# A change to a kernel

A Trainium2 kernel in raw Bass. Each change is traced through the code before it is run; then its result is given, and at the end why.

## The inputs

From the reference program:

~~~python
kernel_name = 'mk_dlrm_tower_d1_rec_r8_b3a1e7'
~~~

The reference program's inputs, by name, type and shape:

~~~text
dense_ctx: float32 [512, 16]
ids: int32 [512, 26]
tbl_0: float32 [12500, 32]
tbl_1: float32 [1250, 32]
tbl_2: float32 [1250, 32]
tbl_3: float32 [1000, 32]
tbl_4: float32 [12500, 32]
tbl_5: float32 [1000, 32]
tbl_6: float32 [1250, 32]
tbl_7: float32 [1250, 32]
tbl_8: float32 [1000, 32]
tbl_9: float32 [12500, 32]
tbl_10: float32 [1000, 32]
tbl_11: float32 [12500, 32]
tbl_12: float32 [125000, 32]
tbl_13: float32 [1000, 32]
tbl_14: float32 [12500, 32]
tbl_15: float32 [125000, 32]
tbl_16: float32 [12500, 32]
tbl_17: float32 [1000, 32]
tbl_18: float32 [1000, 32]
tbl_19: float32 [125000, 32]
tbl_20: float32 [125000, 32]
tbl_21: float32 [12500, 32]
tbl_22: float32 [1000, 32]
tbl_23: float32 [125000, 32]
tbl_24: float32 [125000, 32]
tbl_25: float32 [12500, 32]
W_top1: float32 [272, 512]
b_top1: float32 [512]
W_top2: float32 [512, 256]
b_top2: float32 [256]
W_top3: float32 [256, 1]
L0_rec_W1: float32 [128, 26, 26]
L0_rec_b1: float32 [128]
L0_rec_W2: float32 [128, 128, 26]
L0_rec_b2: float32 [128]
~~~

## The kernel

This version passes the check below. Parts that the changes do not touch are left out, as marked.

~~~python
from contextlib import ExitStack
import concourse.bass as bass
from concourse import mybir
from concourse.alu_op_type import AluOpType as ALU
F32 = mybir.dt.float32
BF16 = mybir.dt.bfloat16
I32 = mybir.dt.int32
ACT = mybir.ActivationFunctionType
AX = mybir.AxisListType
P = 128
NF = 26
NH = NF // 2
K = 32
B = 512
G = B // P
NT = P // 4
PARTS = ((0, NH), (NH, NF - 2), (NF - 2, NF))
Q1 = (NH + 1) // 2
Q2 = NH - Q1
NIN = NH + Q1 * (Q1 - 1) // 2 + Q2 * (Q2 - 1) // 2
SGL = NIN
ONE = SGL + NH
HALF = 64
ACR = HALF
NX = Q1 * Q2
MC = ACR + NX
assert ONE + 2 == HALF
BLK = 8
ROWS = 64
NB = 2 * (NT // BLK)
XBLK = 8
TB = NB + NT // XBLK
LW = 2 * (HALF + NX)
L3_AT = 1
OH_AT = (3, 5)
WARM_CTX, WARM_T = 9, 14
RING = 4
MIX = NX + NH * NH
PR = NIN + NX + NIN + 1
PR_ACROSS, PR_OWN, PR_ONE = NIN, NIN + NX, PR - 1
GR = NH * NF + NH * NH
GCH = (127, 128, 126, 126)
GC = len(GCH)
GOFF = tuple(sum(GCH[:i]) for i in range(GC))
assert sum(GCH) == GR and GOFF[2] <= NH * NF and GCH[2] == GCH[3]
H = 128
CTX = 16
SLOTS = P // CTX
CTX_SLOTS = ("hi", "mid", "lo", None, "hi", "mid", "hi", None)
D1, D2 = 512, 256
OH = (3, 5, 8, 10, 13, 17, 18, 22)
OH_PAIRS = ((0, 13, 17), (0, 18, 22), (1, 3, 5), (1, 13, 17), (2, 3, 5), (2, 8, 10), (3, 3, 5), (3, 8, 10))
NP = len(OH_PAIRS)
OH_A = [i for i, f in enumerate(OH) if f < NH]
OH_B = [i for i, f in enumerate(OH) if f >= NH]
A_WHOLE = (0, 1, 2, 3)
R_ACT = (0, 1)
OH_FIRST, OH_FIRST_AT = 2, 18
T_AT = tuple(range(0, NB, 2)) + tuple(range(NB, TB))
OCT = 8
OR = 1000 // OCT
M1, M2 = D1 // P, D2 // P
def inner_pairs():
    at, out = NH, []
    for q_first, q_end in ((0, Q1), (Q1, NH)):
        for p in range(q_first, q_end - 1):
            n = q_end - 1 - p
            out.append((at, p, p + 1, n))
            at += n
    assert at == NIN
    return out
def build(nc, a, y):
    with ExitStack() as ctx:
        def sb(name, shape, dt=F32):
            return ctx.enter_context(nc.sbuf_tensor(name, shape, dt))
        def sem(name):
            return ctx.enter_context(nc.semaphore(name))
# ... lines 78 to 81 left out
        R = sb("r", [P, NT, 4, NF])
        t_in = sb("t_in", [P, NF, P])
        t_ac = sb("t_ac", [P, NH, P])
        gram = sb("gram", [P, GC, P])
        ident = sb("ident", [P, P])
        w1 = sb("w1", [P, NF, NF])
# ... lines 88 to 96 left out
        mix = sb("mix", [P, NF, MIX])
# ... lines 98 to 105 left out
        ctx_in = sb("ctx_in", [P, G, CTX])
        ctx_part = sb("ctx_part", [P, G, CTX], BF16)
        ctx_rest = [sb(f"ctx_rest{i}", [P, G, CTX]) for i in range(2)]
        ctx_x = sb("ctx_x", [P, G, SLOTS, CTX])
        ctx_t = sb("ctx_t", [P, G, P], BF16)
        wt1 = sb("wt1", [P, 2, D1])
        wt1c_in = t_in[:, 4:8, :].rearrange("p j b -> p (j b)")
        wt1c_mid = sb("wt1c_mid", [P, D1], BF16)
        wt1c_rest = [t_in[:, 0:4, :].rearrange("p j b -> p (j b)"), wt1c_in]
        wt1c = sb("wt1c", [P, D1], BF16)
        wt2 = sb("wt2", [P, M1, D2])
        z = sb("z", [P, 2, P])
        h1 = sb("h1", [P, M1, P])
        h2 = sb("h2", [P, M2, P])
        yrow = sb("yrow", [1, B])
        octet = sb("octet", [P, NP, 2, P], I32)
        onehot = octet[:, :, :, :].bitcast(F32)
        small_tbl = sb("small_tbl", [P, len(OH), OCT * K])
        place_in = sb("place_in", [P, NP, 2], I32)
        place = sb("place", [P, NP, 2])
        mask = sb("mask", [P, NP, 2, OCT])
        iota_p = sb("iota_p", [P, 1], I32)
        iota_pf = sb("iota_pf", [P, 1])
        iota_a = sb("iota_a", [P, OCT], I32)
        iota_af = sb("iota_af", [P, OCT])
        masked = ctx_x[:, :, :, :].rearrange("p g s c -> p (g s c)").rearrange("p (f a d) -> p f a d", f=2, a=OCT)
        gram_dram = nc.dram_tensor("gram_scratch", [GR, P], F32, kind="Internal").ap()
        ring = [ctx.enter_context(nc.psum_tensor(f"ring{i}", [P, 512], F32)) for i in range(RING)]
        sg = [ctx.enter_context(nc.psum_tensor(f"sg_{x}", [P, 512], F32)) for x in "ab"]
        sgt = [bank[:, 0:NT * NH].rearrange("p (t f) -> p t f", f=NH) for bank in sg]
        h1p = ctx.enter_context(nc.psum_tensor("h1p", [P, M1, P], F32))
        h2y = ctx.enter_context(nc.psum_tensor("h2y", [P, 4, P], F32))
# ... lines 138 to 141 left out
        w1_in = sem("w1_in")
        rows_in = sem("rows_in")
        ctx_loaded = sem("ctx_loaded")
# ... lines 145 to 148 left out
        ctx_split = sem("ctx_split")
# ... lines 150 to 157 left out
        gap_zeroed = sem("gap_zeroed")
# ... lines 159 to 163 left out
        t_out = sem("t_out")
# ... lines 165 to 167 left out
        z2_done = sem("z2_done")
        z1_done = sem("z1_done")
        z1_ready = sem("z1_ready")
        z2_ready = sem("z2_ready")
        h1_done = sem("h1_done")
        h1_ready = sem("h1_ready")
        h2_done = sem("h2_done")
        h2_ready = sem("h2_ready")
        y_done = sem("y_done")
        y_ready = sem("y_ready")
        y_out = sem("y_out")
        octet_first = sem("octet_first")
        octet_rest = sem("octet_rest")
        place_loaded = sem("place_loaded")
        small_a_in = sem("small_a_in")
        small_b_in = sem("small_b_in")
        iota_ready = sem("iota_ready")
        octet_step = sem("octet_step")
        onehot_ready = sem("onehot_ready")
        picked = sem("picked")
        masked_ready = sem("masked_ready")
        picked_out = sem("picked_out")
        kb_ready = sem("kb_ready")
        def cut(count, most):
            return [(j, min(most, count - j)) for j in range(0, count, most)]
        pre = [("ctx", 0, 0), ("small", 0, 0)]
        pre += [("mix", x, 1) for x in range(NF)]
        pre += [("wg", 0, 0)]
        EARLY = len(pre)
        pre += [("v_ac", j, n) for j, n in cut(NH, 4)]
        LATE = len(pre)
        pre += [("v_in", j, n) for j, n in cut(NH, 4)]
        LATER = len(pre)
        pre += [("v_in", NH + j, n) for j, n in cut(NH, 4)]
        at = {b: n for n, b in enumerate(pre)}
        turns = [("pre", n) for n in range(EARLY)] + [("t", n) for n in range(TB)]
        def picks(g):
            return [("oh", n) for n, pair in enumerate(OH_PAIRS) if pair[0] == g]
# ... lines 206 to 215 left out
        def bank_of(kind, n):
            return ring[turn_of[kind, n] % RING]
        def bank_free(kind, n):
            i = turn_of[kind, n] - RING
            if i < 0:
                return None
            old, m = turns[i]
            if old == "h1":
                return h1_ready, M1 * (m + 1)
            return {"pre": pre_out, "t": t_out, "z1": z1_ready, "oh": picked_out}[old], m + 1
        def h1_of(g):
            return [h1p[:, 0, :], h1p[:, 1, :]] + [bank_of("h1", g)[:, m * P:(m + 1) * P] for m in range(2)]
        def pick_bank(g, n):
            if g > 1:
                return bank_of("oh", n)[:, :]
            return [h1p, h2y, h1p, h1p][n][:, :, :].rearrange("p m b -> p (m b)")
        h1_tail = [bank[:, 0:P] for bank in ring if bank is not bank_of("z1", G - 1)] + [sg[0][:, 0:P]]
        MIX_OUT = [at[("mix", NH - 1, 1)] + 1, at[("mix", NF - 1, 1)] + 1]
        def picked_of(g, f):
            return any(pair[0] == g and f in pair[1:] for pair in OH_PAIRS)
        def rows_of(g, f0, f1):
            return sum(not picked_of(g, f) for f in range(f0, f1))
        def lc(c, col, n):
            o = c * HALF + col if col < HALF else 2 * HALF + c * NX + col - HALF
            return l[:, :, o:o + n]
        def vcol(c, js, col, n):
            if col < HALF:
                return vh_in[:, js, c * HALF + col:c * HALF + col + n]
            return vh_ac[:, js, c * HALF + col - HALF:c * HALF + col - HALF + n]
        block = ctx.enter_context(nc.Block())
        @block.sync
        def _(sp):
            sp.dma_start(idx[:, :, :], a["ids"].rearrange("(g p) f -> p g f", p=P)).then_inc(ids_in, 16)
            sp.dma_start(w2t[:, :, :], a["L0_rec_W2"]).then_inc(w2_in, 16)
            sp.dma_start(w1[:, :, :], a["L0_rec_W1"]).then_inc(w1_in, 16)
            sp.dma_start(octet[0:OR, 0:OH_FIRST, :, :], a["octet_ids"][:, 0:OH_FIRST, :, :]).then_inc(octet_first, 16)
            sp.dma_start(place_in[:, :, :], a["place_ids"]).then_inc(place_loaded, 16)
            def load_tables(half, done):
                for i in half:
                    sp.dma_start(small_tbl[0:OR, i, :], a[f"tbl_{OH[i]}"].rearrange("(r a) d -> r (a d)", a=OCT)).then_inc(done, 16)
            load_tables(OH_B, small_b_in)
            for s in range(SLOTS):
                sp.dma_start(wt1c_in[s * CTX:(s + 1) * CTX, :], a["W_top1"][2 * P:2 * P + CTX, :]).then_inc(wt1c_loaded, 16)
            sp.dma_start(octet[0:OR, OH_FIRST:NP, :, :], a["octet_ids"][:, OH_FIRST:NP, :, :]).then_inc(octet_rest, 16)
            load_tables(OH_A, small_a_in)
            sp.dma_start(wt1[:, :, :], a["W_top1"][0:2 * P, :].rearrange("(c p) n -> p c n", p=P)).then_inc(wt_in, 16)
            sp.dma_start(wt2[:, :, :], a["W_top2"].rearrange("(c p) n -> p c n", p=P)).then_inc(wt_in, 16)
            for g in range(G):
                sp.wait_ge(t_out, TB * g + NB)
                sp.dma_start(gram_dram[0:NH * NF, :].rearrange("(u v) b -> u v b", v=NF),
                             t_in[SGL:SGL + NH, :, :]).then_inc(gram_a_stored, 16)
                sp.dma_start(gram_dram[NH * NF:GR, :].rearrange("(u v) b -> u v b", v=NH),
                             t_in[HALF + SGL:HALF + SGL + NH, NH:NF, :]).then_inc(gram_b_stored, 16)
                sp.wait_ge(gram_a_stored, 16 * (g + 1))
                for i in range(2):
                    sp.dma_start(gram[0:GCH[i], i, :], gram_dram[GOFF[i]:GOFF[i] + GCH[i], :]).then_inc(gram_in, 16)
                sp.wait_ge(gram_b_stored, 16 * (g + 1))
                sp.dma_start(gram[0:GCH[2], 2:GC, :],
                             gram_dram[GOFF[2]:GR, :].rearrange("(c p) b -> p c b", c=2)).then_inc(gram_in, 16)
            sp.wait_ge(y_ready, G)
            sp.dma_start(y.rearrange("b o -> o b"), yrow[:, :]).then_inc(y_out, 16)
            sp.wait_ge(y_out, 16)
        @block.gpsimd
        def _(pool):
            pool.memset(ident[:, :], 0.0).then_inc(ident_step, 1)
            pool.wait_ge(ident_step, 1)
            pool.affine_select(out=ident[:, :], in_=ident[:, :], compare_op=ALU.not_equal, fill=1.0, base=0,
                               pattern=[[-1, P]], channel_multiplier=1).then_inc(ident_step, 1)
            pool.iota(iota_p[:, :], pattern=[[0, 1]], base=0, channel_multiplier=1).then_inc(iota_ready, 1)
            pool.iota(iota_a[:, :], pattern=[[1, OCT]], base=0, channel_multiplier=0).then_inc(iota_ready, 1)
            pool.wait_ge(ids_in, 16)
            for g in range(G):
                for f in range(NF):
                    if picked_of(g, f):
                        continue
                    part = [c for c, (f0, f1) in enumerate(PARTS) if f0 <= f < f1][0]
                    pool.indirect_dma_start(
                        out=emb[:, g, f * K:(f + 1) * K], out_offset=None, in_=a[f"tbl_{f}"][:, :],
                        in_offset=bass.IndirectOffsetOnAxis(ap=idx[:, g, f:f + 1], axis=0),
                    ).then_inc(gathered[g][part], 16)
        @block.vector
        def _(dve):
            dve.memset(ctx_x[:, :, :, :], 0.0).then_inc(ctx_split, 1)
            dve.memset(sample_of[:, :], 0.0).then_inc(sample_mask, 1)
            dve.wait_ge(sample_mask, 1)
# ... lines 301 to 303 left out
            for c in range(2):
                dve.memset(lc(c, ONE, 1), 1.0)
                dve.memset(lc(c, ONE + 1, 1), 0.0)
                dve.memset(vh_in[:, c * NH:(c + 1) * NH, c * HALF:(c + 1) * HALF], 0.0)
                dve.memset(vh_in[:, (1 - c) * NH:(2 - c) * NH, c * HALF + SGL:(c + 1) * HALF], 0.0)
            dve.memset(vh_ac[:, :, NX:HALF], 0.0)
            dve.memset(t_ac[P // 4:HALF, :, :], 0.0).then_inc(gap_zeroed, 1)
            dve.wait_ge(ctx_loaded, 16)
            x = ctx_in
            for n, part in enumerate(("hi", "mid", "lo")):
                dve.tensor_copy(ctx_part[:, :, :], x[:, :, :]).then_inc(ctx_split, 1)
                dve.wait_ge(ctx_split, 2 * n + 2)
                for s in range(SLOTS):
                    if CTX_SLOTS[s] == part:
                        last = dve.tensor_copy(ctx_x[:, :, s, :], ctx_part[:, :, :])
                if n < 2:
                    last = dve.tensor_tensor(ctx_rest[n][:, :, :], x[:, :, :], ctx_part[:, :, :], ALU.subtract)
                    x = ctx_rest[n]
                last.then_inc(ctx_split, 1)
                dve.wait_ge(ctx_split, 2 * n + 3)
            dve.memset(R[:, 0:NT // 2, :, :], 0.0)
            dve.wait_ge(w1_in, 16)
            dve.tensor_tensor(w1ab, w1[:, 0:NH, NH:NF], w1[:, NH:NF, 0:NH].rearrange("p v u -> p u v"), ALU.add)
            for c in range(2):
                o = c * NH
                last = dve.tensor_tensor(w1x[c].rearrange("p (u v) -> p u v", v=Q2), w1[:, o:o + Q1, o + Q1:o + NH],
                                         w1[:, o + Q1:o + NH, o:o + Q1].rearrange("p v u -> p u v"), ALU.add)
            last.then_inc(w1_ready, 1)
            dve.wait_ge(w1_ready, 1)
# ... lines 333 to 345 left out
                last = dve.tensor_copy(w1p[d][:, PR_OWN:PR_ONE], w1p[1 - d][:, 0:NIN])
            last.then_inc(w1_ready, 1)
            wga = w1g[:, 0:NH * NF].rearrange("p (u v) -> p u v", v=NF)
            dve.tensor_copy(wga[:, :, 0:NH], w1[:, 0:NH, 0:NH])
            dve.tensor_copy(wga[:, :, NH:NF], w1ab)
            dve.tensor_copy(w1g[:, NH * NF:GR].rearrange("p (u v) -> p u v", v=NH), w1[:, NH:NF, NH:NF]).then_inc(w1_ready, 1)
            def mixed(c, x0, x1, quarters):
                first, n = (0, NH * NH) if not quarters else (NH * NH, NX)
                if c == 0:
                    first = NX - first if not quarters else 0
                v = mix[:, c * NH + x0:c * NH + x1, first:first + n]
                return v.rearrange("p x (u v) -> p x u v", v=NH if not quarters else Q2)
            def own_squares(dst, x, first, n, width, by_row):
                flat = mix[:, :, :].rearrange("p x m -> p (x m)")
                others = dst.shape[1]
                step, j_step = (MIX + width, 1) if by_row else (MIX + 1, width)
                base = x * MIX + first
                whole = n if base + n * step <= NF * MIX else n - 1
                src = flat[:, base:base + whole * step].rearrange("p (q m) -> p q m", m=step)
                dve.tensor_copy(dst[:, :, 0:whole].rearrange("p j q -> p q j"), src[:, :, 0:(others - 1) * j_step + 1:j_step])
                if whole < n:
                    o = base + whole * step
                    dve.tensor_copy(dst[:, :, whole:n].rearrange("p j q -> p (q j)"), flat[:, o:o + (others - 1) * j_step + 1:j_step])
            def mixed_terms(c):
                dve.wait_ge(pre_out, MIX_OUT[c])
                def m(x, xn, u, un):
                    v = mixed(c, x, x + xn, False)
                    return v[:, :, u:u + un, :] if c == 0 else v[:, :, :, u:u + un].rearrange("p x j u -> p x u j")
                def sums(dst, x, xn, u, un):
                    return dve.tensor_tensor(dst, m(x, xn, u, un), m(u, un, x, xn).rearrange("p q x j -> p x q j"), ALU.add)
# ... lines 376 to 381 left out
            def add_unmixed(c):
                dve.wait_ge(pre_out, MIX_OUT[1])
                dve.wait_ge(vh_mixed, c + 1)
                js, w = slice((1 - c) * NH, (2 - c) * NH), prod[:, (1 - c) * NH:(2 - c) * NH, :]
                v, x = vcol(c, js, 0, NIN), vcol(c, slice(0, NH), ACR, NX)
                if c == 0:
                    dve.tensor_copy(vcol(c, js, ONE, 1), w[:, :, PR_ONE:PR])
                dve.tensor_tensor(v, v, w[:, :, 0:NIN], ALU.add)
                dve.tensor_tensor(x, x, w[:, :, PR_ACROSS:PR_OWN], ALU.add).then_inc(vh_ready, 1)
# ... lines 391 to 393 left out
                    def m(x, xn, u, un):
                        v = mixed(c, x, x + xn, True)
                        u -= x0
                        return v[:, :, u:u + un, :] if quarter == 0 else v[:, :, :, u:u + un].rearrange("p x j u -> p x u j")
# ... lines 398 to 404 left out
                dve.wait_ge(vh_mixed, 3 + c)
                js, w = slice(c * NH, (c + 1) * NH), prod[:, c * NH:(c + 1) * NH, :]
                v = vcol(c, js, 0, NIN)
                if c == 0:
                    dve.tensor_copy(vcol(c, js, ONE, 1), w[:, :, PR_ONE:PR])
                dve.tensor_tensor(v, v, w[:, :, PR_OWN:PR_ONE], ALU.add).then_inc(vh_ready, 1)
            def to_one_hot(n0, n1, step):
                dve.tensor_scalar(octet[0:OR, n0:n1, :, :], octet[0:OR, n0:n1, :, :], 3, None,
                                  ALU.logical_shift_right).then_inc(octet_step, 1)
                dve.wait_ge(octet_step, step)
                dve.tensor_scalar(onehot[0:OR, n0:n1, :, :], octet[0:OR, n0:n1, :, :], iota_pf[0:OR, 0:1], None,
                                  ALU.is_equal).then_inc(onehot_ready, 1)
            def one_hot():
                dve.wait_ge(iota_ready, 2)
                dve.tensor_copy(iota_pf[:, :], iota_p[:, :]).then_inc(octet_step, 1)
                dve.tensor_copy(iota_af[:, :], iota_a[:, :]).then_inc(octet_step, 1)
                dve.wait_ge(octet_first, 16)
                to_one_hot(0, OH_FIRST, 3)
                dve.wait_ge(place_loaded, 16)
                dve.tensor_scalar(place_in[:, :, :], place_in[:, :, :], OCT - 1, None, ALU.bitwise_and).then_inc(octet_step, 1)
                dve.wait_ge(octet_step, 4)
                dve.tensor_copy(place[:, :, :], place_in[:, :, :]).then_inc(octet_step, 1)
                dve.wait_ge(octet_step, 5)
                n = NP * 2
                dve.tensor_tensor(mask[:, :, :, :].rearrange("p g f a -> p (g f) a"),
                                  place[:, :, :].rearrange("p g f -> p (g f)").unsqueeze(2).to_broadcast([P, n, OCT]),
                                  iota_af[:, :].unsqueeze(1).to_broadcast([P, n, OCT]), ALU.is_equal).then_inc(octet_step, 1)
                dve.wait_ge(octet_step, 6)
            def one_hot_rest():
                dve.wait_ge(octet_rest, 16)
                to_one_hot(OH_FIRST, NP, 7)
            def pick(g, first=0, end=NP):
                for kind, n in picks(g)[first:end]:
                    dve.wait_ge(picked, n + 1)
                    src = pick_bank(g, n).rearrange("p (f a d) -> p f a d", f=2, a=OCT)
                    pair = mask[:, n, :, :].unsqueeze(3).to_broadcast([P, 2, OCT, K])
                    if n > 0:
                        dve.wait_ge(picked_out, n)
                    dve.tensor_tensor(masked, src, pair, ALU.mult).then_inc(masked_ready, 1)
                    dve.wait_ge(masked_ready, n + 1)
                    f0, f1 = OH_PAIRS[n][1:]
                    dst = emb[:, g, :].rearrange("p (f d) -> p f d", d=K)[:, f0:f1 + 1:f1 - f0, :]
                    dve.tensor_reduce(dst, masked.rearrange("p f a d -> p f d a"), AX.X, ALU.add).then_inc(picked_out, 1)
            def take_part(g, part):
                f0, f1 = PARTS[part]
                c = f0 // NH
                o = f0 - c * NH
                w = f1 - f0
                dve.wait_ge(gathered[g][part], 16 * rows_of(g, f0, f1))
                own = [n for kind, n in picks(g) if f0 <= OH_PAIRS[n][1] < f1]
                if own:
# ... lines 456 to 458 left out
                if g > 0 and part == 0:
                    dve.wait_ge(t_done, TB * (g - 1) + NB)
                dve.wait_ge(singles, 3 * g + part + 1)
                dve.tensor_copy(lc(c, SGL + o, w), sgt[c][:, :, o:o + w]).then_inc(singles_out, 1)
            def fill_r(g, part):
                if g > 0 and part == 0:
                    dve.wait_ge(t_done, TB * g)
                if g in R_ACT:
                    return
# ... lines 468 to 473 left out
                dve.tensor_tensor(R[:, :, :, f0:f1], sgt[c][:, :, o:o + w].unsqueeze(2).to_broadcast(form),
                                  sample_of[:, :].unsqueeze(1).unsqueeze(3).to_broadcast(form), ALU.mult).then_inc(r_ready, 1)
            def squares(c):
                return dve.tensor_tensor(lc(c, 0, NH), sgt[c], lc(c, SGL, NH), ALU.mult)
            def products(c, runs):
                for col, p, q, n in runs:
                    last = dve.tensor_tensor(lc(c, col, n), sgt[c][:, :, q:q + n],
                                             lc(c, SGL + p, 1).to_broadcast([P, NT, n]), ALU.mult)
                return last
            inner = inner_pairs()
            across = [(ACR + p * Q2, p, Q1, Q2) for p in range(Q1)]
            def build_a(g):
                take_part(g, 0)
                dve.wait_ge(singles_out, 3 * g + 1)
                squares(0)
                products(0, inner).then_inc(pairs, 1)
                fill_r(g, 0)
                if g in A_WHOLE:
                    products(0, across).then_inc(pairs, 1)
            def build_b(g):
                take_part(g, 1)
                fill_r(g, 1)
                dve.wait_ge(singles_out, 3 * g + 2)
                products(1, inner[:Q1 - 1])
                take_part(g, 2)
                dve.wait_ge(singles_out, 3 * g + 3)
                squares(1)
                products(1, inner[Q1 - 1:]).then_inc(pairs, 1)
                fill_r(g, 2)
                if g not in A_WHOLE:
                    products(0, across).then_inc(pairs, 1)
                products(1, across).then_inc(pairs, 1)
            def split_wt1c():
                mid, lo = slice(P // 2, 3 * P // 4), slice(3 * P // 4, P)
                low = slice(P // 2, P)
                dve.wait_ge(wt1c_loaded, 16 * SLOTS)
                dve.tensor_copy(wt1c[:, :], wt1c_in[:, :]).then_inc(wt1c_split, 1)
                dve.wait_ge(wt1c_split, 1)
                dve.tensor_tensor(wt1c_rest[0][low, :], wt1c_in[low, :], wt1c[low, :], ALU.subtract).then_inc(wt1c_split, 1)
                dve.wait_ge(wt1c_split, 2)
                dve.tensor_copy(wt1c[mid, :], wt1c_rest[0][mid, :])
                dve.tensor_copy(wt1c_mid[lo, :], wt1c_rest[0][lo, :]).then_inc(wt1c_split, 1)
                dve.wait_ge(wt1c_split, 3)
                dve.tensor_tensor(wt1c_rest[1][lo, :], wt1c_rest[0][lo, :], wt1c_mid[lo, :], ALU.subtract).then_inc(wt1c_split, 1)
                dve.wait_ge(wt1c_split, 4)
                dve.tensor_copy(wt1c[lo, :], wt1c_rest[1][lo, :]).then_inc(wt1c_split, 1)
            dve.memset(R[:, NT // 2:NT, :, :], 0.0).then_inc(zeroed, 1)
            one_hot()
            split_wt1c()
            one_hot_rest()
            build_a(0)
            pick(0)
            build_b(0)
            mixed_terms(0)
            add_unmixed(0)
            mixed_terms(1)
# ... lines 530 to 541 left out
        def _(pe):
            def keep_warm(count, bank, free=None):
                if free:
                    pe.wait_ge(*free)
                for _ in range(count):
                    pe.matmul(bank[:, 0:P], ident[:, :], ident[:, :], start=True, stop=True)
            def prepare(n):
                kind, c, m = pre[n]
                ps = bank_of("pre", n)
                if bank_free("pre", n):
                    pe.wait_ge(*bank_free("pre", n))
                if kind == "small":
                    pe.wait_ge(rows_in, 16 * 5)
                    last = pe.transpose(ps[:, 0:10], rows[:, :], ident[0:10, 0:10])
                elif kind == "ctx":
                    keep_warm(WARM_CTX, h1p[:, 0, :])
                    pe.wait_ge(ctx_split, 7)
                    for g in range(G):
                        last = pe.transpose(ps[:, g * P:(g + 1) * P], ctx_x[:, g, :, :].rearrange("p s c -> p (s c)"), ident[:, :])
                elif kind == "mix":
                    if c == 0:
                        pe.wait_ge(w1_ready, 3)
                        pe.wait_ge(pre_out, at[("small", 0, 0)] + 1)
                        pe.wait_ge(w2_in, 16)
                    last = pe.matmul(ps[:, 0:PR + MIX], w2t[:, c, :], w1_of[c // NH], start=True, stop=True)
                elif kind == "wg":
                    pe.wait_ge(w1_ready, 4)
                    for i in range(GC):
                        w = GCH[i]
                        last = pe.transpose(ps[0:w, i * H:(i + 1) * H], w1g[:, GOFF[i]:GOFF[i] + w], ident[:, :])
                else:
                    if kind == "v_ac":
                        pe.wait_ge(vh_ready, 2)
                    else:
                        pe.wait_ge(vh_ready, 3 if c < NH else 4)
                    v = {"v_ac": vh_ac, "v_in": vh_in}[kind]
                    for i in range(m):
                        last = pe.transpose(ps[0:v.shape[2], i * H:(i + 1) * H], v[:, c + i, :], ident[:, :])
                last.then_inc(pre_done, 1)
            def t_block(g, n, first):
# ... lines 582 to 584 left out
                elif n == NB:
                    pe.wait_ge(pairs, 4 * (g + 1))
                pe.wait_ge(*bank_free("t", TB * g + n))
                ps = bank_of("t", TB * g + n)
                if n < NB:
                    pe.wait_ge(*bank_free("t", TB * g + n + 1))
                    banks = [ps, bank_of("t", TB * g + n + 1)]
                    for i in range(BLK):
# ... lines 593 to 602 left out
                for i in range(XBLK):
                    t = (n - NB) * XBLK + i
                    s = slice(i * 4 * NH, (i + 1) * 4 * NH)
                    pe.matmul(ps[0:NX, s], l[:, t, P:P + NX], R[:, t, :, NH:NF], start=True, stop=True)
                    last = pe.matmul(ps[HALF:HALF + NX, s], l[:, t, P + NX:LW], R[:, t, :, 0:NH], start=True, stop=True)
                last.then_inc(t_done, 1)
            def look_up(g, first=0, end=NP):
                for kind, n in picks(g)[first:end]:
                    if n == 0:
                        pe.wait_ge(onehot_ready, 1)
                        pe.wait_ge(small_b_in, 16 * len(OH_B))
                    if n == OH_FIRST:
                        pe.wait_ge(onehot_ready, 2)
                        pe.wait_ge(small_a_in, 16 * len(OH_A))
                    if g == 1:
                        pe.wait_ge(picked_out, n)
                    if g > 1:
                        pe.wait_ge(*bank_free("oh", n))
                    ps = pick_bank(g, n)
                    for i in range(2):
                        f = OH.index(OH_PAIRS[n][1 + i])
                        last = pe.matmul(ps[:, i * OCT * K:(i + 1) * OCT * K], onehot[0:OR, n, i, :],
                                         small_tbl[0:OR, f, :], start=True, stop=True)
                    last.then_inc(picked, 1)
            def gram_part(g):
                pe.wait_ge(gram_in, 48 * (g + 1))
                pe.wait_ge(*bank_free("z1", g))
                for i in range(GC):
                    w = GCH[i]
                    last = pe.matmul(bank_of("z1", g)[:, 0:P], wg[0:w, i, :], gram[0:w, i, :], start=(i == 0), stop=(i == GC - 1))
                last.then_inc(z1_done, 1)
            def z_group(g, first, tail=False):
                def inner(j0, j1, start=False, stop=False):
                    for j in range(j0, j1):
                        last = pe.matmul(z2p, v_in[:, j, :], t_in[:, j, :], start=(start and j == j0), stop=(stop and j == j1 - 1))
                    return last
                def across(start=False, stop=False):
                    for j in range(NH):
                        last = pe.matmul(z2p, v_ac[0:MC, j, :], t_ac[0:MC, j, :], start=(start and j == 0), stop=(stop and j == NH - 1))
                    return last
                if first:
                    pe.wait_ge(t_out, TB * (g + 1))
                    pe.wait_ge(pre_out, LATE)
                    across(start=True)
                    for n in range(LATER, len(pre)):
                        prepare(n)
                    pe.wait_ge(pre_out, LATER)
                    inner(0, NH)
                    gram_part(g)
                    look_up(1, 1)
                    pe.wait_ge(pre_out, len(pre))
                    inner(NH, NF, stop=True).then_inc(z2_done, 1)
                    return
                pe.wait_ge(t_out, TB * g + NB)
                inner(0, NF, start=True)
                if not tail:
                    gram_part(g)
                    pe.wait_ge(t_out, TB * (g + 1))
                    across(stop=True).then_inc(z2_done, 1)
                    return
                pe.wait_ge(t_out, TB * (g + 1))
                across(stop=True).then_inc(z2_done, 1)
                gram_part(g)
                pe.wait_ge(z2_ready, g + 1)
                for m in range(M1):
                    pe.matmul(h1_tail[m], wt1c[:, m * P:(m + 1) * P], ctx_t[:, g, :], start=True, stop=False)
                    pe.matmul(h1_tail[m], wt1[:, 1, m * P:(m + 1) * P], z[:, 1, :], start=False, stop=False)
                pe.wait_ge(z1_ready, g + 1)
                for m in range(M1):
                    pe.matmul(h1_tail[m], wt1[:, 0, m * P:(m + 1) * P], z[:, 0, :],
                              start=False, stop=True).then_inc(h1_done, 1)
            def layer1(g):
                out = h1_of(g)
                def begin(m):
                    s = slice(m * P, (m + 1) * P)
                    pe.matmul(out[m], wt1c[:, s], ctx_t[:, g, :], start=True, stop=False)
                    pe.matmul(out[m], wt1[:, 0, s], z[:, 0, :], start=False, stop=False)
                def close(m):
                    return pe.matmul(out[m], wt1[:, 1, m * P:(m + 1) * P], z[:, 1, :], start=False, stop=True)
                pe.wait_ge(z1_ready, g + 1)
                pe.wait_ge(*bank_free("h1", g))
                begin(0)
                begin(2)
                pe.wait_ge(z2_ready, g + 1)
                close(0)
                begin(1)
                close(1).then_inc(h1_done, 1)
                close(2)
                begin(3)
                close(3).then_inc(h1_done, 1)
            def layer2(g, out, tail=False):
                for m in range(M2):
                    for kc in range(M1):
                        if m == 0:
                            pe.wait_ge(h1_ready, M1 * g + kc + 1)
                        last = pe.matmul(out[m], wt2[:, kc, m * P:(m + 1) * P], h1[:, kc, :],
                                         start=(kc == 0), stop=(kc == M1 - 1))
                    if tail or m == M2 - 1:
                        last.then_inc(h2_done, 1)
            def layer3(g, out, tail=False):
                if not tail:
                    pe.wait_ge(h2_ready, M2 * (g + 1))
                for kc in range(M2):
                    if tail:
                        pe.wait_ge(h2_ready, M2 * g + kc + 1)
                    last = pe.matmul(out, cols[:, 6 + kc:7 + kc], h2[:, kc, :], start=(kc == 0), stop=(kc == M2 - 1))
                last.then_inc(y_done, 1)
# ... lines 710 to 720 left out
            z_group(0, True)
            pe.wait_ge(picked_out, OH_FIRST + len(picks(1)))
            pe.wait_ge(wt_in, 32)
            pe.wait_ge(wt1c_split, 5)
# ... lines 725 to 746 left out
        def _(act):
            act.dma_start(ctx_in[:, :, :], a["dense_ctx"].rearrange("(g p) c -> p g c", p=P)).then_inc(ctx_loaded, 16)
            act.dma_start(rows[0:4, :], a["b_top1"].rearrange("(r n) -> r n", n=P)).then_inc(rows_in, 16)
            act.dma_start(rows[4:6, :], a["b_top2"].rearrange("(r n) -> r n", n=P)).then_inc(rows_in, 16)
# ... lines 751 to 753 left out
            def take_out(n):
# ... lines 755 to 776 left out
                last.then_inc(pre_out, 1)
            def fill_r(g, part):
                f0, f1 = PARTS[part]
                c = f0 // NH
                o, w = f0 - c * NH, f1 - f0
                act.wait_ge(zeroed, 1)
                act.wait_ge(singles_out, 3 * g + part + 1)
                for q in range(4):
                    s = slice(K * q, K * (q + 1))
                    last = act.copy(R[s, :, q, f0:f1], lc(c, SGL + o, w)[s, :, :])
                last.then_inc(r_ready, 1)
# ... lines 788 to 793 left out
            def copy_block(g, n):
                act.wait_ge(t_done, TB * g + n + 1)
                ps = bank_of("t", TB * g + n)
                if n < NB:
                    h, t0 = n % 2, n // 2 * BLK
                    act.copy(t_in[:, :, :].rearrange("p j (t q) -> p j t q", q=4)[:, :, t0:t0 + BLK, 2 * h:2 * h + 2],
                             ps[:, 0:BLK * 2 * NF].rearrange("p (t q j) -> p j t q", q=2, j=NF)).then_inc(t_out, 1)
                else:
                    if g == 0 and n == NB:
                        act.wait_ge(gap_zeroed, 1)
                    src = ps[:, 0:XBLK * 4 * NH].rearrange("p (x j) -> p j x", j=NH)
                    s = slice((n - NB) * 4 * XBLK, (n - NB + 1) * 4 * XBLK)
                    act.copy(t_ac[0:NX, :, s], src[0:NX, :, :])
                    act.copy(t_ac[HALF:HALF + NX, :, s], src[HALF:HALF + NX, :, :]).then_inc(t_out, 1)
            def z_copy(g, order):
                done, ready = (z1_done, z2_done), (z1_ready, z2_ready)
                for i in order:
                    act.wait_ge(done[i], g + 1)
                    src = z2p if i else bank_of("z1", g)[:, 0:P]
                    act.activation(z[:, i, :], src, ACT.Identity, bias=kb[:, i:i + 1]).then_inc(ready[i], 1)
            def relu1(g):
                for m in range(M1):
                    act.wait_ge(h1_done, 2 * g + m // 2 + 1)
                    act.activation(h1[:, m, :], h1_of(g)[m], ACT.Relu, bias=cols[:, m:m + 1]).then_inc(h1_ready, 1)
            def relu2(g):
                act.wait_ge(h2_done, g + 1)
                for m in range(M2):
                    act.activation(h2[:, m, :], h2p[m], ACT.Relu, bias=cols[:, 4 + m:5 + m]).then_inc(h2_ready, 1)
            def y_copy(g, src):
                act.wait_ge(y_done, g + 1)
                yg = yrow[:, g * P:(g + 1) * P]
                act.copy(yg.rearrange("o (q t) -> o t q", q=4), src.rearrange("o (t q) -> o t q", q=4)).then_inc(y_ready, 1)
# ... lines 826 to 833 left out
            def group(g):
                if g in R_ACT:
                    fill_r(g, 1)
                relu1(g - 1)
                if g in R_ACT:
                    fill_r(g, 2)
                relu2(g - 1)
                for n in range(TB):
                    copy_block(g, n)
                    if n == L3_AT:
                        y_copy(g - 1, yp)
            for g in range(1, G - 1):
                group(g)
                z_copy(g, (0, 1))
            group(G - 1)
            z_copy(G - 1, (1, 0))
            for m in range(M1):
                act.wait_ge(h1_done, 2 * (G - 1) + m + 1)
                act.activation(h1[:, m, :], h1_tail[m], ACT.Relu, bias=cols[:, m:m + 1]).then_inc(h1_ready, 1)
            for m in range(M2):
# ... lines 854 to 856 left out
_INS = (["dense_ctx", "ids"] + [f"tbl_{f}" for f in range(NF)]
        + ["W_top1", "b_top1", "W_top2", "b_top2", "W_top3", "L0_rec_W1", "L0_rec_b1", "L0_rec_W2", "L0_rec_b2", "octet_ids", "place_ids"])
def kernel(**inputs):
    import numpy as _np
    import concourse.bacc as _bacc
    from concourse import mybir as _mybir
    from concourse.bass_utils import run_bass_kernel_spmd as _run
    inputs = dict(inputs)
    ids = _np.asarray(inputs["ids"])
    picked = _np.stack([[ids[g * P:(g + 1) * P, f] for f in pair] for g, *pair in OH_PAIRS])
    inputs["octet_ids"] = _np.broadcast_to(picked, (OR,) + picked.shape)
    inputs["place_ids"] = _np.transpose(picked, (2, 0, 1))
    nc = _bacc.Bacc("TRN2", target_bir_lowering=False, num_devices=1)
    arrays, args = {}, {}
    for name in _INS:
        x = inputs[name] if name != "L0_rec_W2" else _np.transpose(_np.asarray(inputs[name]), (1, 2, 0))
        x = _np.ascontiguousarray(x)
        arrays[f"in_{name}"] = x
        args[name] = nc.dram_tensor(f"in_{name}", x.shape, _mybir.dt.from_np(x.dtype), kind="ExternalInput").ap()
    y = nc.dram_tensor("out_y", (B, 1), _mybir.dt.float32, kind="ExternalOutput").ap()
# ... lines 877 to 880 left out
~~~

## The check

Each version is built for the chip and then run in the instruction-level simulator with its race detector on. The run must end, and the outputs must be finite and agree with the reference within bounds. A version can fail by a data race, a semaphore race, a deadlock, NaN or inf, wrong values, a read of memory that it has not written, or a refusal by the build. The simulator fills memory that was never written with NaN and refuses most reads of bytes that still belong to an earlier tile.

## Change 1, to the kernel above

~~~diff
--- before.py
+++ after.py
@@ -55,7 +55,7 @@
 OH_B = [i for i, f in enumerate(OH) if f >= NH]
 A_WHOLE = (0, 1, 2, 3)
 R_ACT = (0, 1)
-OH_FIRST, OH_FIRST_AT = 2, 18
+OH_FIRST, OH_FIRST_AT, CTX_AT = 2, 18, 9
 T_AT = tuple(range(0, NB, 2)) + tuple(range(NB, TB))
 OCT = 8
 OR = 1000 // OCT
@@ -118,8 +118,9 @@
         h1 = sb("h1", [P, M1, P])
         h2 = sb("h2", [P, M2, P])
         yrow = sb("yrow", [1, B])
-        octet = sb("octet", [P, NP, 2, P], I32)
-        onehot = octet[:, :, :, :].bitcast(F32)
+        onehot = sb("onehot", [P, NP, 2, P])
+        id_rows = t_in[0:NP, 10:12, :].rearrange("p j b -> p (j b)").bitcast(I32)
+        octet_rows = t_in[0:NP, 12:14, :].rearrange("p j b -> p (j b)")
         small_tbl = sb("small_tbl", [P, len(OH), OCT * K])
         place_in = sb("place_in", [P, NP, 2], I32)
         place = sb("place", [P, NP, 2])
@@ -176,8 +177,8 @@
         y_done = sem("y_done")
         y_ready = sem("y_ready")
         y_out = sem("y_out")
-        octet_first = sem("octet_first")
-        octet_rest = sem("octet_rest")
+        octet_loaded = sem("octet_loaded")
+        octet_spread = sem("octet_spread")
         place_loaded = sem("place_loaded")
         small_a_in = sem("small_a_in")
         small_b_in = sem("small_b_in")
@@ -190,8 +191,8 @@
         kb_ready = sem("kb_ready")
         def cut(count, most):
             return [(j, min(most, count - j)) for j in range(0, count, most)]
-        pre = [("ctx", 0, 0), ("small", 0, 0)]
-        pre += [("mix", x, 1) for x in range(NF)]
+        pre = [("small", 0, 0)]
+        pre += [("mix", x, 1) for x in range(CTX_AT)] + [("ctx", 0, 0)] + [("mix", x, 1) for x in range(CTX_AT, NF)]
         pre += [("wg", 0, 0)]
         EARLY = len(pre)
         pre += [("v_ac", j, n) for j, n in cut(NH, 4)]
@@ -231,6 +232,10 @@
             return [h1p, h2y, h1p, h1p][n][:, :, :].rearrange("p m b -> p (m b)")
         h1_tail = [bank[:, 0:P] for bank in ring if bank is not bank_of("z1", G - 1)] + [sg[0][:, 0:P]]
         MIX_OUT = [at[("mix", NH - 1, 1)] + 1, at[("mix", NF - 1, 1)] + 1]
+        def spread_bank(i):
+            if i in (2, 3):
+                return (h1p, h2y)[i - 2][:, :, :].rearrange("p m b -> p (m b)")
+            return sg[i % 4][:, :]
         def picked_of(g, f):
             return any(pair[0] == g and f in pair[1:] for pair in OH_PAIRS)
         def rows_of(g, f0, f1):
@@ -246,17 +251,16 @@
         @block.sync
         def _(sp):
             sp.dma_start(idx[:, :, :], a["ids"].rearrange("(g p) f -> p g f", p=P)).then_inc(ids_in, 16)
+            sp.dma_start(id_rows, a["octet_ids"]).then_inc(octet_loaded, 16)
+            sp.dma_start(w1[:, :, :], a["L0_rec_W1"]).then_inc(w1_in, 16)
             sp.dma_start(w2t[:, :, :], a["L0_rec_W2"]).then_inc(w2_in, 16)
-            sp.dma_start(w1[:, :, :], a["L0_rec_W1"]).then_inc(w1_in, 16)
-            sp.dma_start(octet[0:OR, 0:OH_FIRST, :, :], a["octet_ids"][:, 0:OH_FIRST, :, :]).then_inc(octet_first, 16)
-            sp.dma_start(place_in[:, :, :], a["place_ids"]).then_inc(place_loaded, 16)
             def load_tables(half, done):
                 for i in half:
                     sp.dma_start(small_tbl[0:OR, i, :], a[f"tbl_{OH[i]}"].rearrange("(r a) d -> r (a d)", a=OCT)).then_inc(done, 16)
+            sp.dma_start(place_in[:, :, :], a["place_ids"]).then_inc(place_loaded, 16)
             load_tables(OH_B, small_b_in)
             for s in range(SLOTS):
                 sp.dma_start(wt1c_in[s * CTX:(s + 1) * CTX, :], a["W_top1"][2 * P:2 * P + CTX, :]).then_inc(wt1c_loaded, 16)
-            sp.dma_start(octet[0:OR, OH_FIRST:NP, :, :], a["octet_ids"][:, OH_FIRST:NP, :, :]).then_inc(octet_rest, 16)
             load_tables(OH_A, small_a_in)
             sp.dma_start(wt1[:, :, :], a["W_top1"][0:2 * P, :].rearrange("(c p) n -> p c n", p=P)).then_inc(wt_in, 16)
             sp.dma_start(wt2[:, :, :], a["W_top2"].rearrange("(c p) n -> p c n", p=P)).then_inc(wt_in, 16)
@@ -307,21 +311,13 @@
                 dve.memset(vh_in[:, c * NH:(c + 1) * NH, c * HALF:(c + 1) * HALF], 0.0)
                 dve.memset(vh_in[:, (1 - c) * NH:(2 - c) * NH, c * HALF + SGL:(c + 1) * HALF], 0.0)
             dve.memset(vh_ac[:, :, NX:HALF], 0.0)
-            dve.memset(t_ac[P // 4:HALF, :, :], 0.0).then_inc(gap_zeroed, 1)
-            dve.wait_ge(ctx_loaded, 16)
-            x = ctx_in
-            for n, part in enumerate(("hi", "mid", "lo")):
-                dve.tensor_copy(ctx_part[:, :, :], x[:, :, :]).then_inc(ctx_split, 1)
-                dve.wait_ge(ctx_split, 2 * n + 2)
-                for s in range(SLOTS):
-                    if CTX_SLOTS[s] == part:
-                        last = dve.tensor_copy(ctx_x[:, :, s, :], ctx_part[:, :, :])
-                if n < 2:
-                    last = dve.tensor_tensor(ctx_rest[n][:, :, :], x[:, :, :], ctx_part[:, :, :], ALU.subtract)
-                    x = ctx_rest[n]
-                last.then_inc(ctx_split, 1)
-                dve.wait_ge(ctx_split, 2 * n + 3)
-            dve.memset(R[:, 0:NT // 2, :, :], 0.0)
+            dve.wait_ge(iota_ready, 2)
+            dve.tensor_copy(iota_pf[:, :], iota_p[:, :]).then_inc(octet_step, 1)
+            dve.tensor_copy(iota_af[:, :], iota_a[:, :]).then_inc(octet_step, 1)
+            dve.wait_ge(octet_loaded, 16)
+            dve.tensor_scalar(id_rows, id_rows, 3, None, ALU.logical_shift_right).then_inc(octet_step, 1)
+            dve.wait_ge(octet_step, 3)
+            dve.tensor_copy(octet_rows, id_rows).then_inc(octet_step, 1)
             dve.wait_ge(w1_in, 16)
             dve.tensor_tensor(w1ab, w1[:, 0:NH, NH:NF], w1[:, NH:NF, 0:NH].rearrange("p v u -> p u v"), ALU.add)
             for c in range(2):
@@ -349,6 +345,21 @@
             dve.tensor_copy(wga[:, :, 0:NH], w1[:, 0:NH, 0:NH])
             dve.tensor_copy(wga[:, :, NH:NF], w1ab)
             dve.tensor_copy(w1g[:, NH * NF:GR].rearrange("p (u v) -> p u v", v=NH), w1[:, NH:NF, NH:NF]).then_inc(w1_ready, 1)
+            dve.wait_ge(ctx_loaded, 16)
+            x = ctx_in
+            for n, part in enumerate(("hi", "mid", "lo")):
+                dve.tensor_copy(ctx_part[:, :, :], x[:, :, :]).then_inc(ctx_split, 1)
+                dve.wait_ge(ctx_split, 2 * n + 2)
+                for s in range(SLOTS):
+                    if CTX_SLOTS[s] == part:
+                        last = dve.tensor_copy(ctx_x[:, :, s, :], ctx_part[:, :, :])
+                if n < 2:
+                    last = dve.tensor_tensor(ctx_rest[n][:, :, :], x[:, :, :], ctx_part[:, :, :], ALU.subtract)
+                    x = ctx_rest[n]
+                last.then_inc(ctx_split, 1)
+                dve.wait_ge(ctx_split, 2 * n + 3)
+            dve.memset(t_ac[P // 4:HALF, :, :], 0.0).then_inc(gap_zeroed, 1)
+            dve.memset(R[:, 0:NT // 2, :, :], 0.0)
             def mixed(c, x0, x1, quarters):
                 first, n = (0, NH * NH) if not quarters else (NH * NH, NX)
                 if c == 0:
@@ -408,31 +419,24 @@
                 if c == 0:
                     dve.tensor_copy(vcol(c, js, ONE, 1), w[:, :, PR_ONE:PR])
                 dve.tensor_tensor(v, v, w[:, :, PR_OWN:PR_ONE], ALU.add).then_inc(vh_ready, 1)
-            def to_one_hot(n0, n1, step):
-                dve.tensor_scalar(octet[0:OR, n0:n1, :, :], octet[0:OR, n0:n1, :, :], 3, None,
-                                  ALU.logical_shift_right).then_inc(octet_step, 1)
-                dve.wait_ge(octet_step, step)
-                dve.tensor_scalar(onehot[0:OR, n0:n1, :, :], octet[0:OR, n0:n1, :, :], iota_pf[0:OR, 0:1], None,
-                                  ALU.is_equal).then_inc(onehot_ready, 1)
+            def to_one_hot(i):
+                n0, n1 = 2 * i, min(2 * i + 2, NP)
+                dve.wait_ge(octet_spread, i + 1)
+                dve.tensor_scalar(onehot[0:OR, n0:n1, :, :].rearrange("p n f b -> p (n f b)"), spread_bank(i)[0:OR, 0:(n1 - n0) * 2 * P],
+                                  iota_pf[0:OR, 0:1], None, ALU.is_equal).then_inc(onehot_ready, 1)
             def one_hot():
-                dve.wait_ge(iota_ready, 2)
-                dve.tensor_copy(iota_pf[:, :], iota_p[:, :]).then_inc(octet_step, 1)
-                dve.tensor_copy(iota_af[:, :], iota_a[:, :]).then_inc(octet_step, 1)
-                dve.wait_ge(octet_first, 16)
-                to_one_hot(0, OH_FIRST, 3)
+                for i in range(4):
+                    to_one_hot(i)
                 dve.wait_ge(place_loaded, 16)
                 dve.tensor_scalar(place_in[:, :, :], place_in[:, :, :], OCT - 1, None, ALU.bitwise_and).then_inc(octet_step, 1)
-                dve.wait_ge(octet_step, 4)
+                dve.wait_ge(octet_step, 5)
                 dve.tensor_copy(place[:, :, :], place_in[:, :, :]).then_inc(octet_step, 1)
-                dve.wait_ge(octet_step, 5)
+                dve.wait_ge(octet_step, 6)
                 n = NP * 2
                 dve.tensor_tensor(mask[:, :, :, :].rearrange("p g f a -> p (g f) a"),
                                   place[:, :, :].rearrange("p g f -> p (g f)").unsqueeze(2).to_broadcast([P, n, OCT]),
                                   iota_af[:, :].unsqueeze(1).to_broadcast([P, n, OCT]), ALU.is_equal).then_inc(octet_step, 1)
-                dve.wait_ge(octet_step, 6)
-            def one_hot_rest():
-                dve.wait_ge(octet_rest, 16)
-                to_one_hot(OH_FIRST, NP, 7)
+                dve.wait_ge(octet_step, 7)
             def pick(g, first=0, end=NP):
                 for kind, n in picks(g)[first:end]:
                     dve.wait_ge(picked, n + 1)
@@ -520,7 +524,6 @@
             dve.memset(R[:, NT // 2:NT, :, :], 0.0).then_inc(zeroed, 1)
             one_hot()
             split_wt1c()
-            one_hot_rest()
             build_a(0)
             pick(0)
             build_b(0)
@@ -551,10 +554,11 @@
                 if bank_free("pre", n):
                     pe.wait_ge(*bank_free("pre", n))
                 if kind == "small":
+                    for i in range(4):
+                        spread(i)
                     pe.wait_ge(rows_in, 16 * 5)
                     last = pe.transpose(ps[:, 0:10], rows[:, :], ident[0:10, 0:10])
                 elif kind == "ctx":
-                    keep_warm(WARM_CTX, h1p[:, 0, :])
                     pe.wait_ge(ctx_split, 7)
                     for g in range(G):
                         last = pe.transpose(ps[:, g * P:(g + 1) * P], ctx_x[:, g, :, :].rearrange("p s c -> p (s c)"), ident[:, :])
@@ -606,13 +610,22 @@
                     pe.matmul(ps[0:NX, s], l[:, t, P:P + NX], R[:, t, :, NH:NF], start=True, stop=True)
                     last = pe.matmul(ps[HALF:HALF + NX, s], l[:, t, P + NX:LW], R[:, t, :, 0:NH], start=True, stop=True)
                 last.then_inc(t_done, 1)
+            def spread(i):
+                pe.wait_ge(octet_step, 4)
+                if i == 4:
+                    pe.wait_ge(onehot_ready, 1)
+                for n in range(2 * i, min(2 * i + 2, NP)):
+                    o = n % 2 * 2 * P
+                    last = pe.matmul(spread_bank(i)[0:OR, o:o + 2 * P], ident[0:NP, n:n + 1].to_broadcast([NP, OR]), octet_rows,
+                                     start=True, stop=True)
+                last.then_inc(octet_spread, 1)
             def look_up(g, first=0, end=NP):
                 for kind, n in picks(g)[first:end]:
                     if n == 0:
                         pe.wait_ge(onehot_ready, 1)
                         pe.wait_ge(small_b_in, 16 * len(OH_B))
                     if n == OH_FIRST:
-                        pe.wait_ge(onehot_ready, 2)
+                        pe.wait_ge(onehot_ready, 4)
                         pe.wait_ge(small_a_in, 16 * len(OH_A))
                     if g == 1:
                         pe.wait_ge(picked_out, n)
@@ -644,25 +657,22 @@
                     pe.wait_ge(t_out, TB * (g + 1))
                     pe.wait_ge(pre_out, LATE)
                     across(start=True)
+                    look_up(1, 1)
                     for n in range(LATER, len(pre)):
                         prepare(n)
                     pe.wait_ge(pre_out, LATER)
                     inner(0, NH)
                     gram_part(g)
-                    look_up(1, 1)
                     pe.wait_ge(pre_out, len(pre))
                     inner(NH, NF, stop=True).then_inc(z2_done, 1)
                     return
                 pe.wait_ge(t_out, TB * g + NB)
                 inner(0, NF, start=True)
-                if not tail:
-                    gram_part(g)
-                    pe.wait_ge(t_out, TB * (g + 1))
-                    across(stop=True).then_inc(z2_done, 1)
-                    return
                 pe.wait_ge(t_out, TB * (g + 1))
                 across(stop=True).then_inc(z2_done, 1)
                 gram_part(g)
+                if not tail:
+                    return
                 pe.wait_ge(z2_ready, g + 1)
                 for m in range(M1):
                     pe.matmul(h1_tail[m], wt1c[:, m * P:(m + 1) * P], ctx_t[:, g, :], start=True, stop=False)
@@ -673,17 +683,18 @@
                               start=False, stop=True).then_inc(h1_done, 1)
             def layer1(g):
                 out = h1_of(g)
+                z_ready, other, last = (z1_ready, z2_ready), min(g, 1), 1 - min(g, 1)
                 def begin(m):
                     s = slice(m * P, (m + 1) * P)
                     pe.matmul(out[m], wt1c[:, s], ctx_t[:, g, :], start=True, stop=False)
-                    pe.matmul(out[m], wt1[:, 0, s], z[:, 0, :], start=False, stop=False)
+                    pe.matmul(out[m], wt1[:, other, s], z[:, other, :], start=False, stop=False)
                 def close(m):
-                    return pe.matmul(out[m], wt1[:, 1, m * P:(m + 1) * P], z[:, 1, :], start=False, stop=True)
-                pe.wait_ge(z1_ready, g + 1)
+                    return pe.matmul(out[m], wt1[:, last, m * P:(m + 1) * P], z[:, last, :], start=False, stop=True)
+                pe.wait_ge(z_ready[other], g + 1)
                 pe.wait_ge(*bank_free("h1", g))
                 begin(0)
                 begin(2)
-                pe.wait_ge(z2_ready, g + 1)
+                pe.wait_ge(z_ready[last], g + 1)
                 close(0)
                 begin(1)
                 close(1).then_inc(h1_done, 1)
@@ -844,7 +855,7 @@
                         y_copy(g - 1, yp)
             for g in range(1, G - 1):
                 group(g)
-                z_copy(g, (0, 1))
+                z_copy(g, (1, 0))
             group(G - 1)
             z_copy(G - 1, (1, 0))
             for m in range(M1):
@@ -864,7 +875,7 @@
     inputs = dict(inputs)
     ids = _np.asarray(inputs["ids"])
     picked = _np.stack([[ids[g * P:(g + 1) * P, f] for f in pair] for g, *pair in OH_PAIRS])
-    inputs["octet_ids"] = _np.broadcast_to(picked, (OR,) + picked.shape)
+    inputs["octet_ids"] = picked.reshape(len(OH_PAIRS), 2 * P)
     inputs["place_ids"] = _np.transpose(picked, (2, 0, 1))
     nc = _bacc.Bacc("TRN2", target_bir_lowering=False, num_devices=1)
     arrays, args = {}, {}
~~~

### Trace

1. Hunks in order.
 - `CTX_AT = 9` is added.
 - `octet` is dropped. `onehot` becomes its own F32 buffer [128, 8, 2, 128]. `id_rows` is `t_in[0:8, 10:12]` as int32 and `octet_rows` is `t_in[0:8, 12:14]`.
 - Semaphores `octet_loaded` and `octet_spread` replace `octet_first` and `octet_rest`.
 - `pre` is reordered: small, nine mixes, ctx, seventeen mixes, wg.
 - `spread_bank` is new: sg[0], sg[1], h1p, h2y.
 - The sync loads are reordered, with one small `octet_ids` load.
 - DVE: the iota copies, shift and cast move ahead of the w1 work. The ctx split, the `t_ac` memset and the first R memset move after it. `to_one_hot(i)` reads PSUM, and `one_hot_rest` goes.
 - PE: `spread` runs inside "small", the ctx `keep_warm` goes, and the `look_up` wait becomes 4 at n = 2. `look_up(1, 1)` moves earlier and `gram_part` moves after across. `layer1` swaps its z halves for g > 0.
 - ACT: `z_copy` order becomes (1, 0) in the middle groups.
 - Host: `octet_ids` has shape [8, 256].

2. Space. `octet` and `onehot` both take 8*2*128*4 = 8192 bytes per partition, and the new row views lie in `t_in`, so there is no growth.

3. Are the `t_in` rows safe? The early users visible are `wt1c_rest[0]` in j 0:4 and `wt1c_in` in 4:8. Rows 10:14 are disjoint from those. The DMA fills all 8 x 256 elements, and `octet_loaded` 16 precedes the shift. ACT overwrites `t_in` in `copy_block` only after `t_done`, which PE raises after its spread matmuls. The Trainium skill states that MATMULs start and complete in program order, so the overwrite follows the reads.

4. `octet_step` count: `iota_pf` 1, `iota_af` 2, shift 3, cast 4. DVE waits for 3 before the cast, which covers the in-place shift and both iota copies. PE waits for 4. Later come `place_in` 5, `place` 6 and mask 7, with waits 5, 6, 7. Every wait names the exact sum of its producers.

5. Is the spread matmul legal? The stationary operand is `ident[0:8, n:n+1]` broadcast to [8, 125], the moving one is [8, 256] fp32, and the output is [125, 256]. Two outputs at columns 0 and 256 fill 512 fp32, one bank. The second `start=True` clears bits and not data, and neither accumulates. DVE reads one PSUM tensor plus a pointer scalar and writes SBUF. Row n of the ids is copied to 125 partitions as intended. The `i == 4` branch is never taken, since i stops at 3.

6. Could the reordered `pre` deadlock? "small" needs `octet_step` 4, which DVE reaches before the w1 work. The mixes need `w1_ready` 3, and ctx (index 10) needs `ctx_split` 7, after `w1_ready` 4 on DVE. None of that DVE work waits on PE. `one_hot` waits for `octet_spread` 1 to 4, already posted by "small". No cycle appears among the printed lines. `take_out` is partly left out and dispatches on these entries, so it is not judged.

7. Who rewrites the four spread banks, and what orders that after the DVE reads? The reads are `to_one_hot(0)` of sg[0], (1) of sg[1], (2) of h1p and (3) of h2y, raising `onehot_ready` to 1, 2, 3, 4 in that order.

8. The next printed writers are in `look_up`. `picks(0)` is n = 0 and n = 1. For n = 0, `pick_bank(0, 0)` is `[h1p, h2y, h1p, h1p][0]`, that is h1p; for n = 1 it is h2y. At n = 0 PE executes `pe.wait_ge(onehot_ready, 1)` and `pe.wait_ge(small_b_in, 16 * len(OH_B))`. The first means only that sg[0] has been read and `onehot[:, 0:2]` written. The second counts DMAs and says nothing about DVE. With g = 0 neither the `g == 1` wait nor the `bank_free` wait applies.

9. So after `onehot_ready` = 1 PE may issue the n = 0 matmuls into h1p, columns 0:256 and 256:512, all 128 partitions. DVE may still be in `to_one_hot(1)` or `to_one_hot(2)`; the latter reads `h1p[0:125, 0:512]` and posts 3. The n = 1 matmuls go into h2y without any extra wait, while `to_one_hot(3)` reads h2y and posts 4. The wait for 4 sits at n = `OH_FIRST` = 2, after both writes. Can an earlier PE wait cover it? Those printed in `prepare` through "wg" are `octet_step` 4, `rows_in`, `w1_ready` 3 and 4, `ctx_split` 7, `w2_in` and `pre_out`; the DVE ones are all raised before `one_hot()` is called.

10. The call of `look_up(0)` is in left-out lines. Could it lie after a wait on later DVE work? `OH_FIRST_AT` = 18 is below EARLY = 29 and above TB = 12, which suits a position inside `pre`, ahead of the pairs. That is an inference. In the old code the first lookup needed only `onehot_ready` 1, because h1p and h2y carried no one-hot source; now they do. The overlap is also a bank hazard: the Trainium skill's PSUM page says a TensorE write and a VectorE read in one bank and quadrant collide, and engines do not order each other without a semaphore.

11. sg[0] and sg[1]: the singles writers are left out. Fields 13, 17, 18, 22 of group 0 come from picks, which DVE makes after all of `one_hot`, so sg[1] may be covered through `picked_out`; the order of the left-out lines is not asserted.

12. `ctx_x` against `masked`: PE reads `ctx_x` at `pre` index 10. DVE writes `masked` in `pick(0)` only after `picked` 1, from a later PE matmul. That alias holds on the inferred position.

13. `look_up(1, 1)` is n = 3 into h1p. It waits for `picked_out` 3, which follows the n = 2 reduction on DVE, so the earlier h1p contents are consumed.

14. `layer1` for g = 1, 2: `other` = 1 and `last` = 0, so z2 comes first. PE posts `z2_done`, then `z1_done` from `gram_part`; ACT's `z_copy(g, (1, 0))` waits in the same order. For g = 0, `other` = 0 matches the first group's `z1_done` before `z2_done`. Both halves still enter each sum once, with `start` on the ctx matmul.

15. Weighing: index arithmetic, aliases and semaphore counts hold in the printed code. The gap is the n = 0 and n = 1 lookups overwriting h1p and h2y while only `onehot_ready` 1 is required, where 3 and 4 would be needed. The forecast is a data race on those PSUM banks, with residual doubt over a stronger wait in unseen PE lines.

Verdict before the run: it fails with a data race (chance of passing: 17 in 100).

### Result

The version failed with a data race.

~~~text
PsumBankConflict: PSUM bank conflict (core 0): PE WRITE(h1p) and the earlier DVE READ(h1p) both use PSUM bank 6, partitions 0-31, and nothing orders them: the earlier instruction is DVE instruction #70 and engine PE is only synchronized with DVE instructions through #68.
Prior Instruction I-472 : DVE TensorScalarPtr wait:S[octet_spread]>=3 out=[dt.float32@onehot_set+1024:[[2048, 125], [1, 512]]] in=[dt.float32@h1p_set:[[512, 125], [1, 512]], dt.float32@iota_pf_set:[[1, 125], [1, 1]]] op0=AluOpType.is_equal reverse0=False op1=AluOpType.bypass reverse1=False apply_transpose=False is_tensor_scalar_addr=False is_scalar_tensor_tensor=False is_tensor_tensor_scan=False negate_second_output=False  update:S[onehot_ready]++1
Current Instruction I-895 :  PE Matmult wait:S[small_b_in]>=64 out=[dt.float32@h1p_set:[[512, 128], [1, 256]]] in=[dt.float32@small_tbl_set+1024:[[2048, 125], [1, 256]], dt.float32@onehot_set:[[2048, 125], [1, 128]]] start_tensor_calc=True stop_tensor_calc=True tile_size=(128, 128) tile_position=(0, 0) 
~~~

## Trying a fix

Step 9 found this fault. DVE #70, `to_one_hot(2)` reading h1p, races the `n == 0` matmul: `onehot_ready` 1 covers DVE only through #68. A repair on `onehot_ready` must require count 3 for h1p and 4 for h2y; raising the first wait to 4 covers both lookups.

~~~diff
--- before.py
+++ after.py
@@ -623,5 +623,5 @@
                 for kind, n in picks(g)[first:end]:
                     if n == 0:
-                        pe.wait_ge(onehot_ready, 1)
+                        pe.wait_ge(onehot_ready, 4)
                         pe.wait_ge(small_b_in, 16 * len(OH_B))
                     if n == OH_FIRST:
~~~

Count 4 follows all four DVE reads, so neither lookup can overwrite h1p or h2y early. `one_hot()` reaches 4 from the four spreads, which PE issues in "small"; it waits for no lookup, so no cycle shows, and the count never exceeds 4. The later wait for 4 becomes redundant. The remaining risk is a second fault behind this one, in unprinted PE warm-up or `take_out` lines, or in the moved `look_up(1, 1)` and `gram_part`. Chance of passing: 85 in 100.

The patched version passed the check.

The run confirms that waiting for 4 closes the race and that no second fault shows in the simulator; the patched version was not run on a chip. It cures the fault. It gives up the overlap of the n = 0 lookup, which needs only 3, with the `h2y` read that posts 4. The wait for 4 at `OH_FIRST` is now redundant, and the `i == 4` branch in `spread` stays dead.

## Why change 1 failed

The deciding rule is from the PSUM page of the Trainium skill: TensorE and VectorE accesses to one bank and quadrant must be ordered by semaphore. Before the change the one-hot was built from `octet` in SBUF, so count 1 sufficed for the first lookups. On a chip an overlap raises `PSUM_COLLISION`, and colliding reads mostly return wrong data, so results can be wrong if the accesses overlap in time.

The trace in hindsight. The forecast before the run was right. Steps 7 to 9 decided it, and they hold.

Step 10 inferred the position of `look_up(0)` from constants, its call being left out. The message settles the doubt about a stronger wait: none orders the first lookup after the `h1p` read. Step 12 leaned on the same inference. Step 11 left the `sg` banks open because the singles writers are not printed; the patched version passed with them unchanged.

The message does not name the second hazard of step 9, n = 1 into `h2y`. The patched version closes it too, since the wait at n = 0 also precedes that lookup, but no run tested it alone.

To carry over. When a change stages data in a PSUM bank that later matmuls reuse, check that a wait which the writer has passed, on whichever semaphore, covers the last read of that bank. A count that sufficed while the source was in SBUF may cover only the first of several PSUM reads.
